# A change to a kernel

A Trainium2 kernel in raw Bass. Each change is traced through the code before it is run; then its result is given, and at the end why.

## The inputs

From the reference program:

~~~python
kernel_name = 'mk_adaln_d1_jaxref_r8_7e6d00'
_drawn_inputs = setup_inputs
def setup_inputs(seed: int=0):
    np.random.seed(seed)
    _w = jnp.asarray
    def _L0_attn_setup():
        import jax, jax.numpy as jnp
        import numpy as np
        B, S, D = (8, 256, 128)
        EPS = 1e-07
        def _loc_weights(steps):
            idx = jnp.arange(steps)
            location = jnp.abs(idx[None, :] - idx[:, None]).astype(jnp.float32)
            lw = 1.0 / (location + EPS) * (location != 0).astype(jnp.float32)
            return lw
        key = jax.random.key(seed)
        kx, kw = jax.random.split(key)
        x = jax.random.normal(kx, (B, S, D), dtype=jnp.float32)
        limit = float(np.sqrt(6.0 / (D + D)))
        W = jax.random.uniform(kw, (D, D), dtype=jnp.float32, minval=-limit, maxval=limit)
        b = jnp.zeros((D,), dtype=jnp.float32)
        return {'x': x, 'W': W, 'b': b}
    _L0_attn_in = _L0_attn_setup()
    def _L0_ffn_setup():
        import jax, jax.numpy as jnp
        import numpy as np
        D_MODEL, D_FF, N_EXPERTS, TOP_K = (128, 512, 8, 2)
        BATCH, SEQ = (2, 256)
        key = jax.random.key(seed)
        ks = jax.random.split(key, 10)
        s = 0.02
        return {'x': jax.random.normal(ks[0], (BATCH, SEQ, D_MODEL), jnp.float32), 'Wg': jax.random.normal(ks[1], (D_MODEL, N_EXPERTS), jnp.float32) * s, 'W1': jax.random.normal(ks[2], (N_EXPERTS, D_MODEL, D_FF), jnp.float32) * s, 'b1': jnp.zeros((N_EXPERTS, D_FF), jnp.float32), 'W2': jax.random.normal(ks[3], (N_EXPERTS, D_FF, D_MODEL), jnp.float32) * s, 'b2': jnp.zeros((N_EXPERTS, D_MODEL), jnp.float32), 'Ws1': jax.random.normal(ks[4], (D_MODEL, D_FF), jnp.float32) * s, 'bs1': jnp.zeros((D_FF,), jnp.float32), 'Ws2': jax.random.normal(ks[5], (D_FF, D_MODEL), jnp.float32) * s, 'bs2': jnp.zeros((D_MODEL,), jnp.float32)}
    _L0_ffn_in = _L0_ffn_setup()
    _L0_c = _w((lambda *s: np.random.randn(*s).astype(np.float32) * 0.05)(8, 128))
    _L0_wmod = _w((lambda *s: np.random.randn(*s).astype(np.float32) * 0.05)(128, 6 * 128) * 128 ** (-0.5))
    _d = {'L0_attn_x': _L0_attn_in['x'], 'L0_attn_W': _L0_attn_in['W'], 'L0_attn_b': _L0_attn_in['b'], 'L0_ffn_Wg': _L0_ffn_in['Wg'], 'L0_ffn_W1': _L0_ffn_in['W1'], 'L0_ffn_b1': _L0_ffn_in['b1'], 'L0_ffn_W2': _L0_ffn_in['W2'], 'L0_ffn_b2': _L0_ffn_in['b2'], 'L0_ffn_Ws1': _L0_ffn_in['Ws1'], 'L0_ffn_bs1': _L0_ffn_in['bs1'], 'L0_ffn_Ws2': _L0_ffn_in['Ws2'], 'L0_ffn_bs2': _L0_ffn_in['bs2'], 'L0_c': _L0_c, 'L0_wmod': _L0_wmod}
    _x0 = _d['L0_attn_x']
    _d['L0_attn_x'] = jax.random.normal(jax.random.fold_in(jax.random.key(seed), 1), (8, 1024, 128), dtype=_x0.dtype)
    del _x0
    return _d
def setup_inputs(seed=0):
    import zlib
    import numpy as np
    out = dict(_drawn_inputs(seed))
    spreads = {'L0_attn_b': (0.0, 0.8),
     'L0_ffn_b1': (0.0, 0.8),
     'L0_ffn_b2': (0.0, 0.462),
     'L0_ffn_bs1': (0.0, 0.8),
     'L0_ffn_bs2': (0.0, 0.336)}
    factors = {'L0_attn_W': 8.0,
     'L0_ffn_Wg': 2.872,
     'L0_ffn_W1': 5.207,
     'L0_ffn_W2': 4.073,
     'L0_ffn_Ws1': 3.706,
     'L0_ffn_Ws2': 2.849}
    for name, (base, spread) in spreads.items():
        noise = np.random.default_rng([zlib.crc32(name.encode()), seed]).standard_normal(out[name].shape)
        drawn = base * np.exp(spread * noise) if base else spread * noise
        out[name] = jnp.asarray(drawn.astype(out[name].dtype))
    for name, factor in factors.items():
        out[name] = (out[name] * factor).astype(out[name].dtype)
    return out
~~~

## The kernel

This version passes the check below. Parts that the changes do not touch are left out, as marked.

~~~python
from contextlib import ExitStack
import numpy as np
import concourse.bass as bass
from concourse import mybir
F32 = mybir.dt.float32
F32R = mybir.dt.float32r
I32 = mybir.dt.int32
U32 = mybir.dt.uint32
ALU = mybir.AluOpType
ACT = mybir.ActivationFunctionType
AX = mybir.AxisListType
P = 128
B, S, D = 8, 1024, 128
G = S // P
T = B * S
E, F = 8, 512
# ... lines 17 to 20 left out
SMALL = 256
K = TILE // P
# ... lines 23 to 27 left out
SPARE = E * REGION
# ... lines 29 to 34 left out
EPS_ATT = 1e-7
# ... lines 36 to 41 left out
AHEAD = 2 + (B - 2) // 2
# ... lines 43 to 55 left out
class Chain:
    def __init__(self, eng, sem, start):
        self.eng, self.sem, self.start, self.n = eng, sem, start, 0
    def __call__(self, ins, wait=True):
        ins.then_inc(self.sem, 1)
        self.n += 1
        if wait:
            self.eng.wait_ge(self.sem, self.now())
    def now(self):
        return self.start + self.n
def adaln_moe(nc, x, c_t, wmod, w_att, b_att, wg, packs, out):
    with ExitStack() as ctx:
        def sb(name, shape, dt=F32):
            return ctx.enter_context(nc.sbuf_tensor(name, shape, dt))
        def ps(name, shape):
            return ctx.enter_context(nc.psum_tensor(name, shape, F32))
        def sem(name):
            return ctx.enter_context(nc.semaphore(name))
# ... lines 74 to 80 stand in the diff
        minus_half = sb("minus_half", [P, B * G])
        expert_no = sb("expert_no", [P, G, E])
# ... lines 83 to 94 left out
        mod = sb("mod", [P, B, 5, D])
# ... lines 96 to 102 left out
        shift = sb("shift", [P, B * G])
        stats2 = sb("stats2", [P, G, 6])
# ... lines 105 to 115 stand in the diff
        normal = [a.rearrange("p (g d) -> p g d", g=G) for a in
                  (w_ring[:, PACK:PACK + NORMAL], w_ring[:, PACK + NORMAL:PACK + 2 * NORMAL], rows_all[:, 0:NORMAL])]
        work = sb("work", [P, 4 * S + 2 * G * ROW])
        prob = work[:, 0:4 * S].rearrange("p (t s) -> p t s", t=4)
        att_gate = work[:, 4 * S:5 * S].rearrange("p (b d) -> p b d", b=B)
        silu_b = work[:, 5 * S:6 * S].rearrange("p (b q) -> p b q", b=B)
        h_hi, h_lo, q_hi, q_lo = ([sb(f"{n}{i}", [D, S], F32R) for i in range(2)] for n in ("h_hi", "h_lo", "q_hi", "q_lo"))
        watt_hi = sb("watt_hi", [D, D], F32R)
        watt_lo = sb("watt_lo", [D, D], F32R)
        den = sb("den", [P, G])
        rden = sb("rden", [P, G])
        row_1 = sb("row_1", [P, G, ROW])
        last_1 = work[:, 4 * S:4 * S + G * ROW].rearrange("p (g r) -> p g r", g=G)
        last_2 = work[:, 4 * S + G * ROW:4 * S + 2 * G * ROW].rearrange("p (g r) -> p g r", g=G)
# ... lines 130 to 164 left out
        rows_1, rows_2 = (row_1, last_1), (row_2, last_2)
# ... lines 166 to 175 left out
        score = ps("score", [P, 4, 512])
        value = ps("value", [P, 3, 512])
# ... lines 178 to 185 stand in the diff
        shared_loaded = sem("shared_loaded")
        const_ready = sem("const_ready")
# ... lines 188 to 193 left out
        last_step = sem("last_step")
# ... lines 195 to 203 left out
        ln1_pool_step = sem("ln1_pool_step")
        ln1_rstd = sem("ln1_rstd")
# ... lines 206 to 211 stand in the diff
        h_hi_ready = sem("h_hi_ready")
        h_split = sem("h_split")
# ... lines 214 to 217 left out
        qt_ready = sem("qt_ready")
        score_ready = sem("score_ready")
# ... lines 220 to 226 stand in the diff
        rden_ready = sem("rden_ready")
        ln2_step = sem("ln2_step")
        ln2_moments = sem("ln2_moments")
        ln2_pool_step = sem("ln2_pool_step")
        ln2_rstd = sem("ln2_rstd")
        ln2_xhat = sem("ln2_xhat")
        ln2_mod_step = sem("ln2_mod_step")
        ln2_h = sem("ln2_h")
        second_rows = sem("second_rows")
        last_second = sem("last_second")
        h2t_ps_ready = sem("h2t_ps_ready")
# ... lines 238 to 245 left out
        rank_used = sem("rank_used")
        carried = sem("carried")
        slots_ready = sem("slots_ready")
        scattered = [sem(f"scattered{i}") for i in range(2)]
# ... lines 250 to 285 left out
        def wait(eng, on, count):
            if not isinstance(count, int) or count > 0:
                eng.wait_ge(on, count)
        def exists(b):
            return not isinstance(b, int) or 0 <= b < B
# ... lines 291 to 293 left out
        def wait_alone(eng, *waits):
            for on, v in waits:
                wait(eng, on, v)
                if not isinstance(v, int):
                    eng.sem_inc(places_passed, 1)
        @block.sync
        def _(sp):
# ... lines 301 to 315 left out
            for e in range(E):
                at = sp.value_load(pad_at[0:1, e:e + 1], min_val=0, max_val=SPARE - SMALL)
# ... lines 318 to 323 left out
            for par in range(2):
                sp.wait_ge(scattered[par], 16 * 2 * G * B // 2)
# ... lines 326 to 345 left out
            def store(i):
                b, half = fin_parts[i]
                sp.wait_ge(fin_ready, i + 1)
                at = slice(0, G) if half is None else slice(half * K, half * K + K)
                sp.dma_start(out_v[b, :, at.start * D:at.stop * D],
                             res[:, b * G + at.start:b * G + at.stop, :].rearrange("p g d -> p (g d)")).then_inc(stored, 16)
# ... lines 352 to 360 left out
        def _(pool):
            def rstd_1(b0, b1):
                pool.wait_ge(ln1_moments, b1)
                rs = rstd[:, b0 * G:b1 * G]
                nc.gpsimd.tensor_scalar(rs, moments[:, b0 * G:b1 * G, 1], EPS_LN, None, ALU.add).then_inc(ln1_pool_step, b1 - b0)
                pool.wait_ge(ln1_pool_step, b1)
                nc.gpsimd.tensor_tensor(rs, rs, minus_half[:, 0:(b1 - b0) * G], ALU.pow).then_inc(ln1_rstd, b1 - b0)
            step = Chain(pool, const_step, 0)
            nc.gpsimd.iota(lw_mask[:, :].rearrange("p (g q) -> p g q", q=P), pattern=[[1, 2 * G - 1], [G, P]],
# ... lines 370 to 381 stand in the diff
            step(nc.gpsimd.memset(ones[:, :], 1.0), wait=False)
            for rows in normal:
                step(nc.gpsimd.memset(rows[:, :, D:D + 1], 1.0), wait=False)
            pool.wait_ge(const_step, step.now())
            rstd_1(0, 1)
            step(nc.gpsimd.memset(carry[:, :], 0.0), wait=False)
            step(nc.gpsimd.memset(sums[:, :, :, :], 0.0), wait=False)
            for sums_of in prefix:
                step(nc.gpsimd.memset(sums_of[:, 0:G // 2, :], 0.0), wait=False)
            step(nc.gpsimd.iota(expert_no[:, :, :], pattern=[[0, G], [1, E]], base=0, channel_multiplier=0,
                                allow_small_or_imprecise_dtypes=True), wait=False)
            step(nc.gpsimd.iota(token_no[:, :], pattern=[[1, G]], base=0, channel_multiplier=G,
                                allow_small_or_imprecise_dtypes=True), wait=False)
            step(nc.gpsimd.iota(region_at[:, :], pattern=[[REGION, E]], base=0, channel_multiplier=0,
                                allow_small_or_imprecise_dtypes=True), wait=False)
            step(nc.gpsimd.iota(tile_no[:, :, :], pattern=[[1, LARGE_TILES], [0, E]], base=0, channel_multiplier=0,
                                allow_small_or_imprecise_dtypes=True), wait=False)
            step(nc.gpsimd.iota(pad_rows[:, :, D:D + 1].bitcast(I32), pattern=[[0, SMALL // P]], base=NOWHERE, channel_multiplier=0))
            nc.gpsimd.tensor_copy(carry[0:1, :], region_at[0:1, :]).then_inc(const_ready, 1)
            def modulation(b0, b1, start):
                pool.wait_ge(mod_evac, 2 * b1)
                step = Chain(pool, mod_step, start)
                for at in (0, 2):
                    shift_, scale = (mod[:, b0:b1, at + i, :] for i in range(2))
                    gate = att_gate[:, b0:b1, :] if at == 0 else mod[:, b0:b1, 4, :]
                    sz = half_sign[:, b0:b1, :]
                    step(nc.gpsimd.tensor_scalar(scale, scale, 1.0, None, ALU.add), wait=False)
                    step(nc.gpsimd.tensor_scalar(sz, gate, 0.0, -0.5, ALU.is_ge, ALU.add))
                    step(nc.gpsimd.tensor_tensor(gate, gate, sz, ALU.mult))
                    step(nc.gpsimd.tensor_scalar(gate, gate, 0.125, 4.0, ALU.max, ALU.mult))
                    step(nc.gpsimd.tensor_tensor(gate, gate, sz, ALU.mult))
                    if at == 0:
                        step(nc.gpsimd.tensor_tensor(scale, scale, gate, ALU.mult), wait=False)
                        step(nc.gpsimd.tensor_tensor(shift_, shift_, gate, ALU.mult))
                return start + step.n
            def add_shift(b):
                pool.wait_ge(ln1_xhat, b + 1)
# ... lines 419 to 438 stand in the diff
                                             (rows_1, rows_2)[k][b % 2][:, g, :], None).then_inc(scattered[b % 2], 16)
# ... lines 440 to 486 stand in the diff
                par, n = pos % RING, FRONT + CYCLE * i + pos
                if rows_of(pos) == TILE:
# ... lines 489 to 504 left out
        def _(act):
# ... lines 506 to 511 left out
            nc.scalar.activation(silu[:, :], c_sb[:, :], ACT.Exp, scale=-1.0).then_inc(silu_exp, 1)
            act.wait_ge(distance_ready, 1)
            nc.scalar.activation(lw[:, :], lw_mask[:, :], ACT.Abs).then_inc(distance_abs, 1)
            def modulation(n0, n1):
                for n in range(n0, n1):
                    act.wait_ge(mod_ps_ready, n + 1)
                    if n % 2 == 0:
                        nc.scalar.activation(att_gate[:, n // 2, :], value[:, n % 3, 2 * D:3 * D], ACT.Copy)
                        nc.scalar.activation(mod[:, n // 2, 0:2, :].rearrange("p m d -> p (m d)"),
                                             value[:, n % 3, 0:2 * D], ACT.Copy).then_inc(mod_evac, 1)
                    else:
                        nc.scalar.activation(mod[:, n // 2, 2:5, :].rearrange("p m d -> p (m d)"),
                                             value[:, n % 3, 0:3 * D], ACT.Copy).then_inc(mod_evac, 1)
# ... lines 525 to 531 stand in the diff
                                               scale=rstd[:, at:at + 1], bias=shift[:, at:at + 1])
                if g1 == G:
                    ins.then_inc(ln1_xhat, 1)
            def transposed(b, par, half, bank=misc[:, :]):
                wait_alone(act, (ht_ps_ready, 2 * b + half + 1))
                at = slice(half * 512, half * 512 + 512)
                nc.scalar.activation(h_f[half], bank, ACT.Identity,
                                     scale=mod_col[:, 2, bass.ds(b, 1)], bias=mod_col[:, 0, bass.ds(b, 1)]).then_inc(ht_ready, 1)
                act.wait_ge(ht_ready, 2 * b + half + 1)
                nc.scalar.activation(h_hi[par][:, at], h_f[half], ACT.Copy).then_inc(h_hi_ready, 1)
# ... lines 542 to 545 left out
            def weights(b, t):
                act.wait_ge(score_used, G * b + t + 1)
                nc.scalar.activation(prob[:, t % 4, :], prob[:, t % 4, :], ACT.Tanh).then_inc(tanh_done, 1)
                act.wait_ge(tanh_done, G * b + t + 1)
                nc.scalar.activation(prob[:, t % 4, :], prob[:, t % 4, :], ACT.Exp).then_inc(exp_done, 1)
            def second_copy(b):
                act.wait_ge(ln2_h, b + 1)
                nc.scalar.activation(rows_2[b % 2][:, :, 0:D], rows_1[b % 2][:, :, 0:D], ACT.Copy).then_inc(second_rows, 1)
            def stage_h2t(b, half, bank=misc[:, :]):
                act.wait_ge(h2t_ps_ready, 2 * b + half + 1)
                nc.scalar.activation(h2_t[:, b * S + half * 512:b * S + half * 512 + 512], bank, ACT.Identity,
                                     scale=mod_col[:, 3, b:b + 1], bias=mod_col[:, 1, b:b + 1]).then_inc(h2t_staged, 1)
            def gap_exponent(b):
                act.wait_ge(gap_ready, b + 1)
                nc.scalar.activation(gap_e[:, :], gap[:, :], ACT.Exp).then_inc(gap_exp, 1)
            def batch(b, par):
# ... lines 562 to 568 left out
                if exists(b - 2):
                    gap_exponent(b - 2)
# ... lines 571 to 575 left out
                if exists(b + 1):
                    transposed(b + 1, 1 - par, 1)
                weights(b, 2)
                if exists(b + 1):
# ... lines 580 to 583 left out
                if exists(b + 1):
                    queries(b + 1, 1 - par, 1)
                for part in ahead_2[1:2]:
                    normalise(b + 2, *part)
# ... lines 588 to 601 stand in the diff
                if b == 0:
                    normalise(b + 2)
# ... lines 604 to 614 left out
            def split_x(n, par, src):
                wait(act, up_ready, HALVES * (n - 1))
                rows = src.shape[-1]
                nc.scalar.activation(xt_hi[par][:, 0:rows], src, ACT.Copy).then_inc(x_hi_ready, 1)
# ... lines 619 to 628 left out
            def shared_rows(n):
                return h2_t[:, n * TILE:(n + 1) * TILE]
            act.wait_ge(shared_loaded, 16)
# ... lines 632 to 646 stand in the diff
            split_x(4, 0, shared_rows(4))
            relu(3, w_shared, 1)
            split_x(5, 1, shared_rows(5))
            gap_exponent(B - 1)
            act.wait_ge(h2t_staged, 2 * B)
            for n in range(4, FRONT):
                if 5 < n + 1 < FRONT:
                    split_x(n + 1, (n + 1) % 2, shared_rows(n + 1))
# ... lines 655 to 659 left out
            def expert_x(i, pos):
                act.wait_ge(xt_ps_ready, CYCLE * i + pos + 1)
                split_x(FRONT + CYCLE * i + pos, pos % 2, xt_ps[:, 0:rows_of(pos)])
# ... lines 663 to 695 left out
        def _(dve):
# ... lines 697 to 709 left out
            def shift_1(b0, b1):
                dve.wait_ge(ln1_rstd, b1)
                nc.vector.scalar_tensor_tensor(out=shift[:, b0 * G:b1 * G], in0=moments[:, b0 * G:b1 * G, 0], scalar=-1.0,
                                               in1=rstd[:, b0 * G:b1 * G], op0=ALU.mult, op1=ALU.mult).then_inc(ln1_ready, b1 - b0)
            def moments_2(b):
                moments_of(b, stats2, moments2, ln2_step, ln2_moments, (att_added, b + 1))
# ... lines 716 to 721 left out
            nc.vector.tensor_copy(silu_b[:, :, :], silu[:, :].rearrange("p (b o) -> p b o", o=1).to_broadcast([P, B, P])).then_inc(silu_ready, 1)
# ... lines 723 to 729 left out
            lw_chain(nc.vector.tensor_scalar(lw[:, :], lw[:, :], EPS_ATT, None, ALU.add))
            def location_weights(t):
                at = slice((G - 1 - t) * P, (G - t) * P)
                lw_chain(nc.vector.reciprocal(lw[:, at], lw[:, at]))
                lw_chain(nc.vector.scalar_tensor_tensor(out=lw[:, at], in0=lw_mask[:, at], scalar=0.0, in1=lw[:, at], op0=ALU.not_equal, op1=ALU.mult))
            def split_h(b, par, half):
                at = slice(half * 512, half * 512 + 512)
                dve.wait_ge(h_hi_ready, 2 * b + half + 1)
                nc.vector.tensor_tensor(h_lo[par][:, at], h_f[half], h_hi[par][:, at].bitcast(F32), ALU.subtract).then_inc(h_split, 1)
            def split_q(b, par, half, bank=misc[:, :]):
                at = slice(half * 512, half * 512 + 512)
                dve.wait_ge(q_hi_ready, 2 * b + half + 1)
                nc.vector.scalar_tensor_tensor(out=q_lo[par][:, at], in0=bank, scalar=batt_sb[:, 0:1], in1=q_hi[par][:, at].bitcast(F32),
                                               op0=ALU.add, op1=ALU.subtract).then_inc(qt_ready, 1)
            half_w = lw[:, (G - 1) * P:(G - 1) * P + S // 2], lw[:, (G - 1) * P + S // 2:(G - 1) * P + S]
            lw_chain(nc.vector.reciprocal(half_w[0], half_w[0]))
            dve.wait_ge(watt_hi_ready, 1)
            nc.vector.tensor_tensor(watt_lo[:, :], watt_sb[:, :], watt_hi[:, :].bitcast(F32), ALU.subtract).then_inc(watt_split, 1)
# ... lines 748 to 750 left out
            for half in range(2):
                split_q(0, 0, half, score[:, 2 + half, :])
# ... lines 753 to 764 stand in the diff
                ins.then_inc(ln2_xhat, 1)
            def weigh(b, t):
                if isinstance(b, int) and b == 0 and t > 0:
                    location_weights(t)
                dve.wait_ge(score_ready, G * b + t + 1)
                wait(dve, value_step, G * b + t - 3)
# ... lines 771 to 799 stand in the diff
                nc.vector.tensor_copy(logits[:, :, :].rearrange("p g e -> p (g e)"), misc[:, 0:G * E]).then_inc(logits_ready, 1)
                wait_alone(dve, (logits_ready, b + 1))
# ... lines 802 to 808 left out
                nc.vector.tensor_tensor(gap[:, :], top_v[:, :, 1], top_v[:, :, 0], ALU.subtract).then_inc(gap_ready, 1)
                return step
            def count_chosen(b, step):
                dve.wait_ge(route_step, step.now())
                step(nc.vector.tensor_copy(top_f[:, :, :], top_i[:, :, :]))
                step(nc.vector.tensor_tensor(hot_1[:, :, :], expert_no[:, :, :], top_f[:, :, 0:1].to_broadcast([P, G, E]), ALU.is_equal), wait=False)
                step(nc.vector.tensor_tensor(hot_2[:, :, :], expert_no[:, :, :], top_f[:, :, 1:2].to_broadcast([P, G, E]), ALU.is_equal))
                own = slice(G // 2, G // 2 + G)
                step(nc.vector.tensor_tensor(prefix[0][:, own, :], hot_1[:, :, :], hot_2[:, :, :], ALU.add))
                wait(dve, rank_ps_ready, b)
                for i in range(3):
                    to, by = prefix[1 - i % 2] if i < 2 else prefix[2], slice(G // 2 - 2 ** i, G // 2 + G - 2 ** i)
                    ins = nc.vector.tensor_tensor(to[:, own, :], prefix[i % 2][:, own, :], prefix[i % 2][:, by, :], ALU.add)
# ... lines 822 to 825 left out
            def take_ranks(b):
                dve.wait_ge(rank_ps_ready, b + 1)
                rank = misc[:, 0:E].rearrange("p (o e) -> p o e", o=1).to_broadcast([P, G, E])
                nc.vector.tensor_tensor(place[:, :, :], earlier[:, 0:G, :], rank, ALU.add).then_inc(rank_used, 1)
                nc.vector.tensor_tensor(carry[:, :], carry[:, :], earlier[:, G, :], ALU.add).then_inc(carried, 1)
            def assign(b):
                first_rows, other_rows = rows_1[b % 2], rows_2[b % 2]
                step = Chain(dve, route_step, ROUTE * b + CHOOSE)
                dve.wait_ge(rank_used, b + 1)
                dve.wait_ge(carried, b + 1)
                step(nc.vector.tensor_tensor(hot_1[:, :, :], hot_1[:, :, :], place[:, :, :], ALU.mult), wait=False)
                step(nc.vector.tensor_tensor(hot_2[:, :, :], hot_2[:, :, :], place[:, :, :], ALU.mult))
                step(nc.vector.tensor_reduce(slot_f[:, 0, :], hot_1[:, :, :], AX.X, ALU.add), wait=False)
                step(nc.vector.tensor_reduce(slot_f[:, 1, :], hot_2[:, :, :], AX.X, ALU.add))
                dve.wait_ge(gap_exp, b + 1)
                step(nc.vector.tensor_scalar(gap_1[:, :], gap_e[:, :], 1.0, None, ALU.add))
                step(nc.vector.reciprocal(w_first[:, :], gap_1[:, :]))
                step(nc.vector.tensor_tensor(w_second[:, :], w_first[:, :], gap_e[:, :], ALU.mult))
                dve.wait_ge(ln2_h, b + 1)
                step(nc.vector.tensor_copy(slot[b % 2][:, :, :], slot_f[:, :, :]), wait=False)
                step(nc.vector.tensor_copy(first_rows[:, :, D + 1], w_first[:, :]), wait=False)
                step(nc.vector.tensor_copy(other_rows[:, :, D + 1], w_second[:, :]), wait=False)
                step(nc.vector.tensor_copy(first_rows[:, :, D].bitcast(I32), token_no[:, :]), wait=False)
                step(nc.vector.tensor_scalar(other_rows[:, :, D].bitcast(I32), token_no[:, :], float(T), None, ALU.add))
                nc.vector.tensor_scalar(token_no[:, :], token_no[:, :], float(S), None, ALU.add).then_inc(slots_ready, 1)
                dve.wait_ge(slots_ready, b + 1)
                assert CHOOSE + step.n == ROUTE, step.n
            def split_x(n, par, src):
                dve.wait_ge(x_hi_ready, n + 1)
                rows = src.shape[-1]
                nc.vector.tensor_tensor(xt_lo[par][:, 0:rows], src, xt_hi[par][:, 0:rows].bitcast(F32), ALU.subtract).then_inc(x_split, 1)
            def split_w(m, par, w):
                dve.wait_ge(w_hi_ready, m + 1)
                nc.vector.tensor_tensor(w1_lo[par], w[:, 0:F], w1_hi[par].bitcast(F32), ALU.subtract).then_inc(w_split, 1)
            def batch(b, par):
                weigh(b, 0)
                if exists(b - 2):
# ... lines 863 to 865 left out
                if b == 1:
                    moments_1(AHEAD)
                    shift_1(3, AHEAD)
                weigh(b, 1)
                if exists(b - 2):
# ... lines 871 to 904 stand in the diff
                    moments_1(AHEAD + 2)
# ... lines 906 to 932 stand in the diff
                step(nc.vector.tensor_tensor(last_xhat[:, :, :], last_xhat[:, :, :], scale, ALU.mult))
                nc.vector.tensor_tensor(last_1[:, :, 0:D], last_xhat[:, :, :], shift_, ALU.add).then_inc(ln2_h, 1)
                nc.vector.tensor_tensor(last_2[:, :, 0:D], last_xhat[:, :, :], shift_, ALU.add).then_inc(last_second, 1)
            batches(dve, batch)
            def shared(n):
                par, half = n % 2, n % 2
                dve.wait_ge(down_ready, n + 1)
                step = Chain(dve, y_step, 2 * n)
                bias = w_shared[:, B2_AT:PACK].rearrange("p (o d) -> p o d", o=1).to_broadcast([P, K, D])
                step(nc.vector.tensor_tensor(tile_y[par][:, :, :], yacc[par].rearrange("p (k d) -> p k d", k=K), bias, ALU.add))
                gate = mod[:, n // 2:n // 2 + 1, 4, :].to_broadcast([P, K, D])
                step(nc.vector.tensor_tensor(tile_y[par][:, :, :], tile_y[par][:, :, :], gate, ALU.mult))
                r = res[:, (n // 2) * G + K * half:(n // 2) * G + K * half + K, :]
# ... lines 946 to 955 stand in the diff
            split_x(3, 1, shared_rows(3))
            last_rows()
            count_chosen(B - 1, choose(B - 1))
            split_x(4, 0, shared_rows(4))
            shared(1)
            take_ranks(B - 1)
            shared(2)
            dve.wait_ge(total_ps_ready, 1)
            step = Chain(dve, table_step, 0)
            step(nc.vector.tensor_tensor(count[:, :], misc[:, 0:E], region_at[:, :], ALU.subtract))
            nc.vector.tensor_tensor(pad_at[:, :], count[:, :], region_at[:, :], ALU.add).then_inc(counted, 1)
            assign(B - 1)
            split_x(5, 1, shared_rows(5))
            shared(3)
            own, before_ = slice(E // 2, E // 2 + E), slice(E // 2 - 1, E // 2 + E - 1)
            def tiles_up_to(kind, rows, size, rounding):
# ... lines 972 to 974 left out
                step(nc.vector.tensor_copy(sum_of[0][:, own], tiles_i[:, :]))
# ... lines 976 to 994 left out
            step(nc.vector.tensor_scalar(ends[:, own], ends[:, own], float(LARGE_TILES), None, ALU.min), wait=False)
# ... lines 996 to 999 left out
            step(nc.vector.scalar_tensor_tensor(out=row_at[:, 0:E], in0=rest[:, :], scalar=float(TILE), in1=region_at[:, :],
                                                op0=ALU.mult, op1=ALU.add), wait=False)
# ... lines 1002 to 1091 left out
            def add_last_shared(i):
# ... lines 1093 to 1100 left out
                nc.vector.tensor_tensor(z1, yacc[(i + 2) % RING].rearrange("p (k d) -> p k d", k=K), gate, ALU.mult).then_inc(y_evac, 1)
# ... lines 1102 to 1123 left out
        def _(pe):
# ... lines 1125 to 1141 left out
            def transpose_h(b, half, bank=misc):
# ... lines 1143 to 1145 left out
                if exists(b - 3):
                    pe.wait_ge(rank_used if half else logits_ready, b - 2)
                misc_rows(normal[b % 3], half, bank).then_inc(ht_ps_ready, 1)
# ... lines 1149 to 1153 left out
            def queries(b, par, half, bank=misc):
                pe.wait_ge(h_split, 2 * b + 1 + half)
                if bank is misc:
                    pe.wait_ge(ht_ready if not half else qt_ready, 2 * b + 2 - half)
                at = slice(half * 512, half * 512 + 512)
                product(bank[:, :], (watt_hi[:, :], watt_lo[:, :]), (h_hi[par][:, at], h_lo[par][:, at])).then_inc(qt_ps_ready, 1)
            def scores(b, par, t):
                if t == 0:
                    pe.wait_ge(qt_ready, 2 * b + 2)
                wait(pe, score_used, G * b + t - 1)
                keys = slice(t * P, (t + 1) * P)
                for half in range(2):
                    at = slice(half * 512, half * 512 + 512)
# ... lines 1167 to 1173 stand in the diff
                    c0 = (s % 3) * (D + 1)
                    ins = nc.tensor.matmul(value[:, s // 3, c0:c0 + D + 1], prob[:, t % 4, s * P:(s + 1) * P], normal[b % 3][:, t, :],
                                           start=(t == 0 and s % 3 == 0), stop=(t == G - 1), skip_group_check=True)
                ins.then_inc(value_step, 1)
            def transpose_h2(b, half, bank=misc, rows=xhat2):
                pe.wait_ge(ln2_xhat, b + 1)
                if half and bank is misc:
                    pe.wait_ge(h2t_staged, 2 * b + 1)
                misc_rows(rows, half, bank).then_inc(h2t_ps_ready, 1)
            def gate_logits(b):
                pe.wait_ge(h2t_staged, 2 * b + 2)
                for g in range(G):
                    ins = nc.tensor.matmul(misc[:, g * E:(g + 1) * E], h2_t[:, b * S + g * P:b * S + (g + 1) * P], wg_sb[:, :], start=True, stop=True)
                ins.then_inc(logits_ps_ready, 1)
            def ranks(b):
                pe.wait_ge(chosen_ready, b + 1)
                nc.tensor.matmul(misc[:, 0:E], before[:, :], earlier[:, G, :], start=True, stop=False)
                nc.tensor.matmul(misc[:, 0:E], ones[:, :], carry[:, :], start=False, stop=True).then_inc(rank_ps_ready, 1)
            def batch(b, par):
                scores(b, par, 0)
                if exists(b - 1):
# ... lines 1195 to 1200 left out
                if exists(b - 1):
                    values(b - 1, 1 - par, G - 1)
                if exists(b - 2):
                    if exists(b + 1):
                        pe.wait_ge(ht_ready, 2 * b + 3)
                    ranks(b - 2)
# ... lines 1207 to 1212 left out
                if exists(b + 1):
# ... lines 1214 to 1218 left out
                if exists(b + 1):
                    queries(b + 1, 1 - par, 0)
                scores(b, par, 4)
                values(b, par, 1)
# ... lines 1223 to 1243 stand in the diff
            modulation(0, 4)
            pe.wait_ge(watt_split, 1)
# ... lines 1246 to 1250 left out
            def up(n, m, x_par, w_par, rows=TILE, first=False):
                pe.wait_ge(w_split, m + 1)
                pe.wait_ge(x_split, n + 1)
                for c in range(C):
                    if not first and c % PART == 0:
                        pe.wait_ge(hidden_ready, HALVES * (n - 1) + c // PART + 1)
                    at = slice(c * P, (c + 1) * P)
                    ins = product(score[:, c, 0:rows], (w1_hi[w_par][:, at], w1_lo[w_par][:, at]),
# ... lines 1259 to 1276 left out
            def shared_up(n):
                up(n, 0, n % 2, 0, first=(n == 0))
# ... lines 1279 to 1286 stand in the diff
            pe.wait_ge(rank_used, B - 1)
            transpose_h2(B - 1, 0, misc, last_xhat)
            transpose_h2(B - 1, 1, xt_ps, last_xhat)
            shared_up(2)
            gate_logits(B - 1)
            shared_up(3)
            shared_down(2)
            ranks(B - 1)
# ... lines 1295 to 1366 left out
~~~

## The check

Each version is built for the chip and then run in the instruction-level simulator with its race detector on. The run must end, and the outputs must be finite and agree with the reference within bounds. A version can fail by a data race, a semaphore race, a deadlock, NaN or inf, wrong values, a read of memory that it has not written, or a refusal by the build. The simulator fills memory that was never written with NaN and refuses most reads of bytes that still belong to an earlier tile. The race detector takes semaphore waits and drains, with what follows from them, as order. Queue order serves between TensorE's matmuls and transposes, except in the row-tile case below; on another engine it does not order a compute instruction's write after an earlier compute instruction's read, whatever the distance. It also counts as data races, when nothing orders them, two engines on one PSUM bank and 32-partition quadrant, reads included; two matmuls from different row tiles of one tiling mode into one bank and quadrant; and two Pool instructions in which different Q7 cores both read or both write the same 16 partitions, the cores being counted from each operand's start partition. A wait on an engine's compute instruction covers its earlier compute instructions. Most reads of SBUF or PSUM bytes last written under another tensor's name are refused, padding included.

## Change 1, to the kernel above

~~~diff
--- before.py
+++ after.py
@@ -74,7 +74,6 @@
         rows_x = nc.dram_tensor("rows_x", [X_ROWS, ROW], F32).ap()
         rows_z = nc.dram_tensor("rows_z", [Z_ROWS, D], F32).ap()
         ident = sb("ident", [P, P])
-        offdiag = sb("offdiag", [P, P])
         before = sb("before", [P, P])
         ones = sb("ones", [P, P])
         lw = sb("lw", [P, (2 * G - 1) * P])
@@ -105,11 +104,11 @@
         moments2 = sb("moments2", [P, G, 2])
         rstd2 = sb("rstd2", [P, G])
         NORMAL, ROWS = G * (D + 1), G * ROW
-        rows_all = sb("rows_all", [P, NORMAL + S + ROWS + S])
+        rows_all = sb("rows_all", [P, NORMAL + S + ROWS + NORMAL])
         last_xhat = rows_all[:, 0:S].rearrange("p (g d) -> p g d", g=G)
         xhat2 = rows_all[:, NORMAL:NORMAL + S].rearrange("p (g d) -> p g d", g=G)
         row_2 = rows_all[:, NORMAL + S:NORMAL + S + ROWS].rearrange("p (g r) -> p g r", g=G)
-        attended = rows_all[:, NORMAL + S + ROWS:NORMAL + S + ROWS + S].rearrange("p (g d) -> p g d", g=G)
+        others = rows_all[:, NORMAL + S + ROWS:NORMAL + S + ROWS + NORMAL].rearrange("p (g d) -> p g d", g=G)
         w_exp = [w_ring[:, i * PACK:(i + 1) * PACK] for i in range(RING)]
         w_exp += [rows_all[:, i * PACK:(i + 1) * PACK] for i in range(CYCLE - RING)]
         half_sign = xhat2
@@ -178,8 +177,6 @@
         misc = ps("misc", [P, 512])
         yacc = [value[:, 0, :], value[:, 1, :], misc[:, :]]
         xt_ps = value[:, 2, :]
-        def value_at(s):
-            return value[:, s // 3, (s % 3) * (D + 1):(s % 3) * (D + 1) + D]
         cond_loaded = sem("cond_loaded")
         small_loaded = sem("small_loaded")
         x_in = [sem(f"x_in{i}") for i in range(3)]
@@ -206,6 +203,7 @@
         ln1_ready = sem("ln1_ready")
         ln1_xhat = sem("ln1_xhat")
         shift_added = sem("shift_added")
+        att_scaled = sem("att_scaled")
         att_added = sem("att_added")
         ht_ps_ready = sem("ht_ps_ready")
         ht_ready = sem("ht_ready")
@@ -220,7 +218,6 @@
         score_used = sem("score_used")
         tanh_done = sem("tanh_done")
         exp_done = sem("exp_done")
-        prob_ready = sem("prob_ready")
         value_step = sem("value_step")
         value_used = sem("value_used")
         att_step = sem("att_step")
@@ -370,12 +367,9 @@
                            base=-(G - 1), channel_multiplier=-G, allow_small_or_imprecise_dtypes=True).then_inc(distance_ready, 1)
             step(nc.gpsimd.memset(minus_half[:, :], -0.5), wait=False)
             step(nc.gpsimd.memset(ident[:, :], 0.0), wait=False)
-            step(nc.gpsimd.memset(offdiag[:, :], 1.0), wait=False)
             step(nc.gpsimd.memset(before[:, :], 1.0), wait=False)
             step(nc.gpsimd.memset(pad_rows[:, :, :], 0.0))
             step(nc.gpsimd.affine_select(out=ident[:, :], in_=ident[:, :], compare_op=ALU.not_equal, fill=1.0,
-                                         base=0, pattern=[[-1, P]], channel_multiplier=1), wait=False)
-            step(nc.gpsimd.affine_select(out=offdiag[:, :], in_=offdiag[:, :], compare_op=ALU.not_equal, fill=0.0,
                                          base=0, pattern=[[-1, P]], channel_multiplier=1), wait=False)
             step(nc.gpsimd.affine_select(out=before[:, :], in_=before[:, :], compare_op=ALU.is_gt, fill=0.0,
                                          base=0, pattern=[[1, P]], channel_multiplier=-1), wait=False)
@@ -419,20 +413,20 @@
                 r = res[:, b * G:b * G + G, :]
                 nc.gpsimd.tensor_tensor(r, r, mod[:, b:b + 1, 0, :].to_broadcast([P, G, D]), ALU.add).then_inc(shift_added, 1)
             def rstd_2(b):
-                wait_alone(pool, (ln2_moments, b + 1))
+                pool.wait_ge(ln2_moments, b + 1)
                 nc.gpsimd.tensor_scalar(rstd2[:, :], moments2[:, :, 1], EPS_LN, None, ALU.add).then_inc(ln2_pool_step, 1)
                 pool.wait_ge(ln2_pool_step, b + 1)
                 nc.gpsimd.tensor_tensor(rstd2[:, :], rstd2[:, :], minus_half[:, 0:G], ALU.pow).then_inc(ln2_rstd, 1)
             def expert_rows(b):
                 pool.wait_ge(ln2_xhat, b + 1)
-                pool.wait_ge(h2t_ps_ready, 2 * b + 2)
                 wait(pool, scattered[b % 2], 16 * 2 * G * (b // 2))
                 wait(pool, second_rows, b - 1)
                 scale = mod[:, b:b + 1, 3, :].to_broadcast([P, G, D])
                 shift_ = mod[:, b:b + 1, 2, :].to_broadcast([P, G, D])
-                nc.gpsimd.tensor_tensor(xhat2[:, :, :], xhat2[:, :, :], scale, ALU.mult).then_inc(ln2_mod_step, 1)
+                to = rows_1[b % 2][:, :, 0:D]
+                nc.gpsimd.tensor_tensor(to, xhat2[:, :, :], scale, ALU.mult).then_inc(ln2_mod_step, 1)
                 pool.wait_ge(ln2_mod_step, b + 1)
-                nc.gpsimd.tensor_tensor(rows_1[b % 2][:, :, 0:D], xhat2[:, :, :], shift_, ALU.add).then_inc(ln2_h, 1)
+                nc.gpsimd.tensor_tensor(to, to, shift_, ALU.add).then_inc(ln2_h, 1)
             def scatter(b, m):
                 k, g = m // G, m % G
                 nc.gpsimd.indirect_dma_start(rows_x[:, :], bass.IndirectOffsetOnAxis(ap=slot[b % 2][:, k, g:g + 1], axis=0),
@@ -440,47 +434,47 @@
             def scatter_step(b, m, at):
                 pool.wait_ge(score_used, at + 1)
                 scatter(b, m)
-                if b % 2:
-                    pool.wait_ge(prob_ready, at)
                 scatter(b, m + 1)
-            LATE = 3
+            SOON = 3
             def batch(b, par):
-                if exists(b - 2):
-                    expert_rows(b - 2)
                 if b == 0:
                     rstd_1(2, 3)
                     modulation(2, B, done)
                     rstd_1(3, AHEAD)
-                if exists(b + 1):
+                    add_shift(1)
+                if exists(b - 3):
+                    for i in range(SOON, G):
+                        if 2 * i == G:
+                            pool.wait_ge(second_rows, b - 2)
+                        scatter_step(b - 3, 2 * i, G * b + (i - SOON) * 3 // (G - SOON))
+                if exists(b - 2):
+                    pool.wait_ge(slots_ready, b - 1)
+                    for i in range(SOON if b < B - 1 else 2):
+                        scatter_step(b - 2, 2 * i, G * b + 3 + i)
+                if 0 < b < B - 1:
                     add_shift(b + 1)
-                if exists(b - 3):
-                    for i in range(LATE):
-                        scatter_step(b - 3, 2 * (G - LATE + i), G * b + 1 + i)
-                if exists(b - 1):
                     rstd_2(b - 1)
-                if b == 1:
-                    rstd_1(AHEAD, B)
-                if exists(b - 2):
-                    wait_alone(pool, (slots_ready, b - 1))
-                    for i in range(G - LATE):
-                        if 2 * i == G:
-                            wait_alone(pool, (second_rows, b - 1))
-                        scatter_step(b - 2, 2 * i, G * b + LATE + i)
+                    if b == 1:
+                        rstd_1(AHEAD, B)
+                    expert_rows(b - 1)
+                if b == B - 1:
+                    rstd_2(b - 1)
+                    for i in range(2, G // 2):
+                        scatter_step(b - 2, 2 * i, G * b + 3 + i)
             rstd_1(1, 2)
             done = modulation(0, 1, 0)
             add_shift(0)
             done = modulation(1, 2, done)
             batches(pool, batch)
-            expert_rows(B - 2)
-            for i in range(LATE):
-                scatter(B - 3, 2 * (G - LATE + i))
-                scatter(B - 3, 2 * (G - LATE + i) + 1)
+            pool.wait_ge(second_rows, B - 2)
+            for m in range(G, 2 * G):
+                scatter(B - 3, m)
             rstd_2(B - 1)
             for b, second, copies in ((B - 2, second_rows, B - 1), (B - 1, last_second, 1)):
-                wait_alone(pool, (slots_ready, b + 1))
+                pool.wait_ge(slots_ready, b + 1)
                 for m in range(G):
                     scatter(b, m)
-                wait_alone(pool, (second, copies))
+                pool.wait_ge(second, copies)
                 for m in range(G, 2 * G):
                     scatter(b, m)
             def send(i, pos, paced=True):
@@ -525,7 +519,7 @@
             def normalise(b, g0=0, g1=G):
                 if g0 == 0:
                     act.wait_ge(ln1_ready, b + 1)
-                    wait(act, value_step, G * (b - 2))
+                    wait(act, value_used, b - 2)
                 for g in range(g0, g1):
                     at = b * G + g
                     ins = nc.scalar.activation(normal[b % 3][:, g, 0:D], res[:, at, :], ACT.Identity,
@@ -588,14 +582,18 @@
                 weights(b, 4)
                 if exists(b - 2):
                     second_copy(b - 2)
+                if b == B - 1:
+                    stage_h2t(b - 1, 0)
                 weights(b, 5)
                 if exists(b - 1):
-                    stage_h2t(b - 1, 0)
+                    stage_h2t(b - 1, 1 if b == B - 1 else 0)
                 for part in ahead_2[2:3]:
                     normalise(b + 2, *part)
                 weights(b, 6)
-                if exists(b - 1):
+                if exists(b - 1) and b < B - 1:
                     stage_h2t(b - 1, 1)
+                if b == B - 1:
+                    second_copy(b - 1)
                 for part in ahead_2[3:4]:
                     normalise(b + 2, *part)
                 weights(b, 7)
@@ -632,15 +630,14 @@
             act.wait_ge(h2t_staged, 2 * B - 2)
             split_w(0, w_shared)
             split_x(0, 0, shared_rows(0))
+            gap_exponent(B - 2)
             act.wait_ge(score_ready, G * B)
             split_x(1, 1, shared_rows(1))
-            gap_exponent(B - 2)
             act.wait_ge(value_step, G * B)
             relu(0, w_shared, 0)
             split_x(2, 0, shared_rows(2))
             relu(1, w_shared, 1)
             split_x(3, 1, shared_rows(3))
-            second_copy(B - 2)
             stage_h2t(B - 1, 0)
             stage_h2t(B - 1, 1, xt_ps)
             relu(2, w_shared, 0)
@@ -753,12 +750,12 @@
             at = slice((G - 1) * P, (G - 1) * P + S)
             lw_chain(nc.vector.scalar_tensor_tensor(out=lw[:, at], in0=lw_mask[:, at], scalar=0.0, in1=lw[:, at], op0=ALU.not_equal, op1=ALU.mult))
             dve.wait_ge(const_ready, 1)
-            nc.vector.memset(den[:, :], 0.0)
             shift_1(1, 2)
             def normalise_2(b, to=xhat2):
                 dve.wait_ge(ln2_rstd, b + 1)
                 if to is xhat2:
                     wait(dve, ln2_h, b)
+                    wait(dve, h2t_ps_ready, 2 * b)
                 for g in range(G):
                     ins = nc.vector.tensor_scalar(to[:, g, :], res[:, bass.ds(b * G + g, 1), :].rearrange("p o d -> p (o d)"),
                                                   moments2[:, g, 0:1], rstd2[:, g:g + 1], ALU.subtract, ALU.mult)
@@ -771,29 +768,28 @@
                 at = (G - 1 - t) * P
                 nc.vector.tensor_tensor(prob[:, t % 4, :].rearrange("p (h n) -> p h n", h=2), score[:, 2 * (t % 2):2 * (t % 2) + 2, :],
                                         lw[:, at:at + S].rearrange("p (h n) -> p h n", h=2), ALU.mult).then_inc(score_used, 1)
-            def clear_diagonal(b, t):
-                dve.wait_ge(exp_done, G * b + t + 1)
-                own = prob[:, t % 4, t * P:(t + 1) * P]
-                nc.vector.tensor_tensor(own, own, offdiag[:, :], ALU.mult).then_inc(prob_ready, 1)
             def attend(b):
                 dve.wait_ge(value_step, G * b + G)
-                step = Chain(dve, att_step, b)
                 for i in range(3):
                     n = min(3, G - 3 * i)
-                    col = value[:, i, 0:n * (D + 1)].rearrange("p (s d) -> p s d", d=D + 1)[:, :, D]
-                    ins = nc.vector.tensor_scalar(den[:, 3 * i:3 * i + n], col, EPS_ATT, None, ALU.add)
-                step(ins)
+                    sums_of = value[:, i, 0:n * (D + 1)].rearrange("p (s d) -> p s d", d=D + 1)
+                    ins = nc.vector.tensor_tensor(others[:, 3 * i:3 * i + n, :], sums_of, normal[b % 3][:, 3 * i:3 * i + n, :], ALU.subtract)
+                ins.then_inc(value_used, 1)
+            def scale_attended(b):
+                dve.wait_ge(value_used, b + 1)
+                step = Chain(dve, att_step, b)
+                step(nc.vector.tensor_scalar(den[:, :], others[:, :, D], EPS_ATT, None, ALU.add))
                 nc.vector.reciprocal(rden[:, :], den[:, :]).then_inc(rden_ready, 1)
                 dve.wait_ge(rden_ready, b + 1)
+                for g in range(G):
+                    ins = nc.vector.scalar_tensor_tensor(out=others[:, g, 0:D], in0=others[:, g, 0:D], scalar=rden[:, g:g + 1], in1=mod[:, b, 1, :],
+                                                         op0=ALU.mult, op1=ALU.mult)
+                ins.then_inc(att_scaled, 1)
+            def add_attended(b):
+                dve.wait_ge(att_scaled, b + 1)
                 dve.wait_ge(shift_added, b + 1)
-                for g in range(G):
-                    ins = nc.vector.scalar_tensor_tensor(out=attended[:, g, :], in0=value_at(g), scalar=rden[:, g:g + 1], in1=mod[:, b, 1, :],
-                                                         op0=ALU.mult, op1=ALU.mult)
-                ins.then_inc(value_used, 1)
-            def add_attended(b):
-                dve.wait_ge(value_used, b + 1)
                 r = res[:, b * G:b * G + G, :]
-                nc.vector.tensor_tensor(r, r, attended[:, :, :], ALU.add).then_inc(att_added, 1)
+                nc.vector.tensor_tensor(r, r, others[:, :, 0:D], ALU.add).then_inc(att_added, 1)
             def choose(b):
                 dve.wait_ge(logits_ps_ready, b + 1)
                 step = Chain(dve, route_step, ROUTE * b)
@@ -871,34 +867,35 @@
                     take_ranks(b - 2)
                 if exists(b - 1):
                     attend(b - 1)
-                clear_diagonal(b, 0)
                 weigh(b, 2)
+                if exists(b - 1):
+                    scale_attended(b - 1)
                 if exists(b + 1):
                     split_h(b + 1, 1 - par, 0)
-                clear_diagonal(b, 1)
                 weigh(b, 3)
                 if exists(b + 1):
                     split_h(b + 1, 1 - par, 1)
-                if exists(b - 1):
-                    add_attended(b - 1)
-                    moments_2(b - 1)
+                if exists(b - 2):
+                    assign(b - 2)
                 if exists(b + 1):
                     split_q(b + 1, 1 - par, 0)
                 if b == 0:
                     moments_1(3)
                 if b == 1:
                     moments_1(AHEAD + 1)
-                clear_diagonal(b, 2)
                 weigh(b, 4)
-                if exists(b - 2):
-                    assign(b - 2)
+                if exists(b - 1):
+                    add_attended(b - 1)
+                    moments_2(b - 1)
                 if exists(b + 1):
                     split_q(b + 1, 1 - par, 1)
-                clear_diagonal(b, 3)
+                if b == B - 1:
+                    normalise_2(b - 1)
                 weigh(b, 5)
-                clear_diagonal(b, 4)
-                if exists(b - 1):
+                if 0 < b < B - 1:
                     normalise_2(b - 1)
+                if b == B - 1:
+                    rows_before_last()
                 if b == 0:
                     moments_1(4)
                 if b == 1:
@@ -906,27 +903,35 @@
                 if b == 0:
                     shift_1(2, 3)
                 weigh(b, 6)
-                clear_diagonal(b, 5)
                 weigh(b, 7)
-                clear_diagonal(b, 6)
                 if b == 1:
                     shift_1(AHEAD, B)
-                clear_diagonal(b, G - 1)
                 if not exists(b + 1):
                     split_w(0, 0, w_shared)
                     split_x(0, 0, shared_rows(0))
-                    split_x(1, 1, shared_rows(1))
                 if exists(b - 1):
                     route_chain[b - 1] = choose(b - 1)
             route_chain = {}
             def shared_rows(n):
                 return h2_t[:, n * TILE:(n + 1) * TILE]
+            def rows_before_last():
+                b = B - 2
+                dve.wait_ge(ln2_xhat, b + 1)
+                dve.wait_ge(scattered[b % 2], 16 * 2 * G * (b // 2))
+                dve.wait_ge(second_rows, b - 1)
+                step = Chain(dve, last_step, 0)
+                to = rows_1[b % 2][:, :, 0:D]
+                scale = mod[:, b:b + 1, 3, :].to_broadcast([P, G, D])
+                shift_ = mod[:, b:b + 1, 2, :].to_broadcast([P, G, D])
+                step(nc.vector.tensor_tensor(to, xhat2[:, :, :], scale, ALU.mult))
+                dve.wait_ge(ln2_h, b)
+                nc.vector.tensor_tensor(to, to, shift_, ALU.add).then_inc(ln2_h, 1)
             def last_rows():
                 dve.wait_ge(ln2_xhat, B)
                 dve.wait_ge(h2t_ps_ready, 2 * B)
                 dve.wait_ge(score_ready, G * B)
                 dve.wait_ge(scattered[1], 16 * 2 * G * (B // 2 - 1))
-                step = Chain(dve, last_step, 0)
+                step = Chain(dve, last_step, 1)
                 scale = mod[:, B - 1:B, 3, :].to_broadcast([P, G, D])
                 shift_ = mod[:, B - 1:B, 2, :].to_broadcast([P, G, D])
                 dve.wait_ge(ln2_h, B - 1)
@@ -946,10 +951,12 @@
                 nc.vector.tensor_tensor(r, r, tile_y[par][:, :, :], ALU.add).then_inc(y_evac, 1)
             count_chosen(B - 2, route_chain[B - 2])
             attend(B - 1)
+            split_x(1, 1, shared_rows(1))
+            take_ranks(B - 2)
+            assign(B - 2)
+            scale_attended(B - 1)
             add_attended(B - 1)
             moments_2(B - 1)
-            take_ranks(B - 2)
-            assign(B - 2)
             normalise_2(B - 1, last_xhat)
             split_x(2, 0, shared_rows(2))
             shared(0)
@@ -1167,7 +1174,7 @@
                     ins = product(score[:, 2 * (t % 2) + half, :], (h_hi[par][:, keys], h_lo[par][:, keys]), (q_hi[par][:, at], q_lo[par][:, at]))
                 ins.then_inc(score_ready, 1)
             def values(b, par, t):
-                pe.wait_ge(prob_ready, G * b + t + 1)
+                pe.wait_ge(exp_done, G * b + t + 1)
                 if t == 0:
                     wait(pe, value_used, b)
                 for s in range(G):
@@ -1223,21 +1230,25 @@
                 if exists(b + 1):
                     queries(b + 1, 1 - par, 1)
                 scores(b, par, 5)
+                if b == B - 1:
+                    pe.wait_ge(rank_used, b - 1)
+                    transpose_h2(b - 1, 0)
                 values(b, par, 2)
+                if b == B - 1:
+                    transpose_h2(b - 1, 1)
                 scores(b, par, 6)
                 values(b, par, 3)
-                if exists(b - 1):
-                    if exists(b + 1):
-                        pe.wait_ge(qt_ready, 2 * b + 4)
-                    else:
-                        pe.wait_ge(rank_used, b - 1)
+                if 0 < b < B - 1:
+                    pe.wait_ge(qt_ready, 2 * b + 4)
                     transpose_h2(b - 1, 0)
+                elif b == B - 1:
+                    gate_logits(b - 1)
                 values(b, par, 4)
-                if exists(b - 1):
+                if 0 < b < B - 1:
                     transpose_h2(b - 1, 1)
                 scores(b, par, 7)
                 values(b, par, 5)
-                if exists(b - 1):
+                if 0 < b < B - 1:
                     gate_logits(b - 1)
             for half in range(2):
                 transpose_h(0, half, score[:, half, :])
@@ -1279,8 +1290,8 @@
             def shared_down(n):
                 down(n, w_shared, n % 2, first=(n < 2))
             shared_up(0)
+            ranks(B - 2)
             shared_up(1)
-            ranks(B - 2)
             pe.wait_ge(value_used, B)
             shared_down(0)
             shared_down(1)
~~~

### Trace

1. The hunks in order:
- `offdiag` is dropped.
- `attended` becomes `others`, [P, 8, 129], at the end of `rows_all`.
- `value_at` and `prob_ready` go; `att_scaled` comes.
- Pool: two `offdiag` instructions go, `expert_rows` writes into `rows_1`, and scatters, `add_shift`, `rstd_2` and the tail are re-paced.
- Act: `normalise` waits `value_used`; batch 7 stages h2 earlier; `second_copy(B-2)` and `gap_exponent(B-2)` move.
- DVE: the `den` memset and `clear_diagonal` go; `attend` is split in two; `assign`, `add_attended` and `normalise_2` move; `rows_before_last` is new; the tail is reordered.
- PE: `values` waits `exp_done`; batch 7 h2 work and `ranks(B-2)` move.

2. Does the arithmetic hold without the mask? `lw` is multiplied by `lw_mask not_equal 0`, so the diagonal of `score*lw` is 0, tanh gives 0 and exp gives 1. In `values`, query chunk s lands on partitions as rows of chunk s, so the own term is exactly `normal[:, s, :]`, ones column included. `others = sums_of - normal[b % 3]` removes both. For i=2, n=2, slices 6:8 on both sides, 258 columns of the bank. `den` then gets all 8 columns from `others[:, :, D]`, so the memset is not needed. The remaining 1023 weights are at least about 0.37 each, so no cancellation of note.

3. Operands of `attend`: one PSUM input, one SBUF input, SBUF output. That is within the Trainium skill's PSUM page, which allows VectorE one tensor input from PSUM. Space shrinks by 512 bytes and grows by 32.

4. Who may overwrite `normal[b%3]` while DVE reads it? `normalise(b)` replaces batch b-3 and waits `value_used` at b-2, which `attend(b-3)` supplies. The last reader, `attend(7)`, uses `normal[1]` inside `w_ring`, where expert packs land later. The loads and their waits are left out. The printed tail computes expert tables after `counted`, long after `attend(7)`, but this cannot be settled from printed lines.

5. Can `normalise(b+2)` in Act batch b deadlock on `value_used` b? `attend(b-1)` follows `take_ranks(b-2)`, which needs `ranks(b-2)`, which waits `ht_ready` 2b+3, from `transposed(b+1, ..., 0)`. The place of the first normalise part is left out; the printed parts 1 to 3 come after `transposed(b+1, ..., 1)`, and those are free of a cycle.

6. `others` reuse: `attend(b)` writes after `add_attended(b-1)`, whose `att_added` `moments_2` waits. `scale_attended` waits `value_used`, then the chain at b+1, then `rden_ready`; `add_attended` waits `att_scaled`. Each in-place step has its wait.

7. `scale_attended(b)` reads `mod[:, b, 1, :]` before the `shift_added` wait that used to cover it. Is Pool's modulation ordered? `shift_1(2, 3)` in batch 0 waits `ln1_rstd` 3, which follows `modulation(0,1)` and `(1,2)`. `shift_1(3, AHEAD)` in batch 1, ahead of `scale_attended(0)`, waits 5, after `modulation(2, B)`. Covered for all b.

8. `xhat2`: Pool only reads it now. `normalise_2(b)` waits `ln2_h` b and the new `h2t_ps_ready` 2b, so both readers of batch b-1 are done. `half_sign` is the same bytes, finished before `rstd_2(0)`.

9. `rows_1`: `expert_rows(b-1)` in Pool batch b waits `scattered[(b-1)%2]` at 256*((b-1)//2). For b=4 that is 256, batch 1; its m 0..5 went out in Pool batch 3 and m 6..15 at the head of batch 4, so the wait is satisfiable. `second_rows` b-2 covers Act's read of batch b-3.

10. Scatter counts. Middle batch: b-3 takes m 6..15, b-2 takes m 0..5, total 16. Batch 7: batch 4 takes 6..15, batch 5 takes 0..3 then 4..7; the tail takes 8..15 after `second_rows` 6. Batches 6 and 7 follow in full. `add_shift` runs 0, 1, then 2..7; `rstd_2` 0..5, 6, 7; `expert_rows` 0..5.

11. Middle-batch liveness: Pool's last paced scatter waits `score_used` 8b+6, that is `weigh(b,5)`, then `rstd_2(b-1)`. DVE calls `normalise_2(b-1)` after `weigh(b,5)`. PE reaches `transpose_h2` after scores 6 and values 3, neither of which needs it; `qt_ready` 2b+4 comes from `split_q` before `weigh(b,5)`.

12. Batch 7 liveness: Pool waits at most 8*7+5=61, that is `weigh(7,4)`, before `rstd_2(6)`; DVE then does `normalise_2(6)` ahead of `weigh(7,5)`. PE has issued scores 5, waits `ln2_xhat` 7, transposes half 0, does values 2, waits `h2t_staged` 13. Act stages after `weights(7,4)`, which needs only `weigh(7,4)`. Half 1 is staged after weights 5, then `gate_logits(6)` waits 14. No cycle.

13. `rows_before_last` waits `scattered[0]` 768 (batches 0, 2, 4); all of batch 4 is issued once `weigh(7,2)` is done. It waits `ln2_h` 6 before adding the seventh, so Pool's six increments and DVE's are ordered. `last_step` goes 0 to 1, and `last_rows` starts at 1. `second_copy(6)` after weights 6 finds `ln2_h` 7 done before `weigh(7,6)`.

14. `misc` bank in batch 7: `rank_used` 6 means `take_ranks(5)` has read it; halves are separated by `h2t_staged` 13; logits wait 14; `ranks(6)` waits `chosen_ready` 7, after the logits read. The collision warning of the Trainium skill's PSUM page is met by those waits.

15. Removing `prob_ready`: `values` waits `exp_done`, and Act had waited `score_used`, so `shared_up(0)` still writes score banks after `weigh(7,7)`. `weigh` still waits `value_step` before reusing a prob slot.

16. Tail: `split_x(1)` follows `attend(7)`, and PE's `shared_up(1)` waits for it; `ranks(6)` needs only `count_chosen(6)`. `take_ranks(6)` then `assign(6)` need `gap_exp` 7, which Act now supplies before its `score_ready` wait, and `ln2_h` 7. `last_rows` waits `scattered[1]` 768, whose last scatters need `second_rows` 6 only.

17. No fault appears. The riskiest new access is DVE's read of `normal[b % 3]` in `attend`, closed against Act by `wait(act, value_used, b - 2)` and resting on unprinted waits against the pack loads. The forecast is a pass.

Verdict before the run: it passes the check (chance of passing: 82 in 100).

### Result

The version passed the check. It also gave the right result on a Trainium2 chip.

## Why change 1 passed

A near version deadlocked:

~~~text
DeadlockException: Deadlock detected!
simulate(): machine quiescent with 60 timeline(s) still parked — deadlock:
  core 0 I-1830: parked on SemWait { wait: SyncWait { sync_type: semaphore, id: 156, ant_name: Some("h2t_ps_ready"), wait_mode: sem_ge_imm, wait_value: Some(1), wait_reg: None }, receive_overhead_ns: 8 }
  core 0 I-2850: parked on SemWait { wait: SyncWait { sync_type: semaphore, id: 150, ant_name: Some("ln2_rstd"), wait_mode: sem_ge_imm, wait_value: Some(1), wait_reg: None }, receive_overhead_ns: 7 }
[cut]
~~~

From that version to this one:

~~~diff
--- before.py
+++ after.py
@@ -443,6 +443,4 @@
                     rstd_1(3, AHEAD)
                     add_shift(1)
-                if b == 1:
-                    rstd_1(AHEAD, B)
                 if exists(b - 3):
                     for i in range(SOON, G):
@@ -452,13 +450,16 @@
                 if exists(b - 2):
                     pool.wait_ge(slots_ready, b - 1)
-                    for i in range(SOON):
+                    for i in range(SOON if b < B - 1 else 2):
                         scatter_step(b - 2, 2 * i, G * b + 3 + i)
                 if 0 < b < B - 1:
                     add_shift(b + 1)
                     rstd_2(b - 1)
+                    if b == 1:
+                        rstd_1(AHEAD, B)
                     expert_rows(b - 1)
                 if b == B - 1:
                     rstd_2(b - 1)
-                    scatter_step(b - 2, 2 * SOON, G * b + 6)
+                    for i in range(2, G // 2):
+                        scatter_step(b - 2, 2 * i, G * b + 3 + i)
             rstd_1(1, 2)
             done = modulation(0, 1, 0)
~~~

Pool and DVE run in fixed orders that must fit each other; the code sets this. In batch 1, DVE runs `normalise_2(0)`, which waits `ln2_rstd` 1, and only afterwards `moments_1(AHEAD + 2)`, the moments of batch 7 since `AHEAD` is 5. `rstd_1(AHEAD, B)` waits `ln1_moments` 8, so it needs that last call.

The near version put `rstd_1(AHEAD, B)` before the scatters and ahead of `rstd_2(0)`, the only source of `ln2_rstd` 1. Pool waited for DVE and DVE for Pool. The message shows I-2850 parked on `ln2_rstd` at 1, and I-1830 on `h2t_ps_ready` at 1, which follows since `transpose_h2(0, ...)` waits `ln2_xhat`. Pool's own wait is in the cut part; its side is read from the code, where the only wait for another engine that the repair moves from before `rstd_2(0)` to behind it in Pool's batch 1 is the one for `ln1_moments` 8. The passing version calls `rstd_2(b - 1)` first; `shift_1(AHEAD, B)` comes later on DVE.

The same hunk closes a later cycle that the near run never reached (not run). In batch 7 the third scatter pair would wait `score_used` 62, from `weigh(7, 5)`, while `normalise_2(6)` stands ahead of that call and needs `rstd_2(6)`. With `SOON if b < B - 1 else 2` Pool waits at most 61 there.

The trace in hindsight. The forecast was right. Steps 11 and 12 decided liveness: 8b+6 in a middle batch against `normalise_2` after `weigh(b,5)`, and 61 in batch 7 against `normalise_2(6)` before it. Step 12 thereby closes the batch 7 cycle. Neither step tested batch 1's `rstd_1(AHEAD, B)` with its wait for `ln1_moments` 8, the place where the near version stopped. Steps 4 and 5 left doubts on unprinted lines, the pack loads over `normal[1]` and the first `normalise` part; the pass shows no race or deadlock there in the simulator, and the chip run gave the right result.

To carry over. When in-order queues are re-paced, place each moved wait against the other engine's program order in the special first and last batches as well as a middle one. Here a prefetch wait such as `ln1_moments` 8 had to stay behind the `rstd_2` that lets DVE reach its producer.
